# A change to a kernel

A Trainium2 kernel in Tile. Each change is traced through the code before it is run; then its result is given, and at the end why.

## The inputs

From the reference program:

~~~python
kernel_name = 'mk_adaln_ffn_d1_seqx_r4_c4f3bc'
~~~

The reference program's inputs, by name, type and shape:

~~~text
x: float32 [8, 256, 512]
cond_2048: float32 [8, 512]
L0_cond_W_ih: float32 [512, 1536]
L0_cond_W_hh: float32 [512, 1536]
L0_cond_b_ih: float32 [1536]
L0_cond_b_hh: float32 [1536]
L0_ffn_w_gate: float32 [512, 8]
L0_ffn_w_gate_up: float32 [8, 512, 512]
L0_ffn_w_down: float32 [8, 256, 512]
L0_ffn_w_sh_gate_up: float32 [512, 2048]
L0_ffn_w_sh_down: float32 [1024, 512]
~~~

## The kernel

This version passes the check below.

~~~python
from collections import deque
from contextlib import ExitStack
import concourse.bass as bass
import concourse.tile as tile
from concourse import mybir
from concourse.masks import make_identity, make_upper_triangular
from concourse._compat import with_exitstack
F32 = mybir.dt.float32
I32 = mybir.dt.int32
AF = mybir.ActivationFunctionType
ALU = mybir.AluOpType
AX = mybir.AxisListType
PSUM = bass.MemoryType.PSUM
P = 128
AHEAD = 2
TS = 16
SC = 4
NS = 2
NH = 4
WINDOWS = (8, 7)
@with_exitstack
def kernel_body(
    ctx: ExitStack,
    tc: tile.TileContext,
    x: bass.AP,
    h0: bass.AP,
    w_ih: bass.AP,
    w_hh: bass.AP,
    b_ih: bass.AP,
    b_hh: bass.AP,
    w_gate: bass.AP,
    w_gate_up: bass.AP,
    w_down: bass.AP,
    w_sh_gate_up: bass.AP,
    w_sh_down: bass.AP,
    out: bass.AP,
):
    nc = tc.nc
    B, T, D = x.shape
    G3 = w_ih.shape[1]
    E = w_gate.shape[1]
    IM = w_down.shape[1]
    ISH = w_sh_down.shape[0]
    NQ = D // P
    NB = T // TS
    NSH = ISH // IM
    NF = IM // P
    assert B * TS == P and D == 512 and G3 == 3 * D and IM == 256 and ISH % IM == 0
    ends = [sum(WINDOWS[: w + 1]) for w in range(len(WINDOWS))]
    assert ends[-1] < NB
    WT = max(WINDOWS) * P
    NT = (2 * WT - E) // P + E
    NM = WT // P
    n_tiles = [(2 * w * P - E) // P + E for w in WINDOWS]
    def window_of(k):
        return next((w for w, e in enumerate(ends) if k < e), None)
    const = ctx.enter_context(tc.tile_pool(name="const", bufs=1))
    wts = ctx.enter_context(tc.tile_pool(name="wts", bufs=1))
    up_pool = ctx.enter_context(tc.tile_pool(name="up", bufs=3))
    down_pool = ctx.enter_context(tc.tile_pool(name="down", bufs=4))
    xpool = ctx.enter_context(tc.tile_pool(name="xpool", bufs=4))
    one = ctx.enter_context(tc.tile_pool(name="one", bufs=1))
    state = ctx.enter_context(tc.tile_pool(name="state", bufs=1))
    two = ctx.enter_context(tc.tile_pool(name="two", bufs=2))
    three = ctx.enter_context(tc.tile_pool(name="three", bufs=2))
    kept = ctx.enter_context(tc.tile_pool(name="kept", bufs=2 * max(WINDOWS) + 2))
    dram = ctx.enter_context(tc.tile_pool(name="dram", bufs=1, space=bass.MemoryType.DRAM))
    ps_gru = ctx.enter_context(tc.tile_pool(name="ps_gru", bufs=1, space=PSUM))
    ps_mm = ctx.enter_context(tc.tile_pool(name="ps_mm", bufs=3, space=PSUM))
    ps_t = ctx.enter_context(tc.tile_pool(name="ps_t", bufs=2, space=PSUM))
    ps_o = ctx.enter_context(tc.tile_pool(name="ps_o", bufs=1, space=PSUM))
    ctx.enter_context(tc.manual_schedule())
    x_tiles = {}
    def load_x(k, queue=nc.sync):
        xt = xpool.tile([P, D], F32, tag="x", name=f"x_{k}")
        queue.dma_start(xt, x[:, k * TS : (k + 1) * TS, :])
        x_tiles[k] = xt
    load_x(0, nc.scalar)
    wih = wts.tile([P, NQ, G3], F32, name="wih")
    for g in range(3):
        nc.sync.dma_start(
            wih[:, :, g * D : (g + 1) * D],
            w_ih[:, g * D : (g + 1) * D].rearrange("(q p) n -> p q n", p=P),
        )
    bias = const.tile([P, G3], F32, name="bias")
    nc.gpsimd.dma_start(bias, b_ih.partition_broadcast(P))
    bias_h = up_pool.tile([P, 2 * D], F32, tag="wu", name="bias_h")
    nc.gpsimd.dma_start(bias_h, b_hh[0 : 2 * D].partition_broadcast(P))
    h = state.tile([P, NQ, 32], F32, name="h")
    nc.vector.memset(h, 0.0)
    h0v = h0.rearrange("b (q j i) -> b j q i", q=NQ, j=4)
    for j in range(4):
        nc.gpsimd.dma_start(h[32 * j : 32 * j + B], h0v[:, j])
    whh = wts.tile([P, NQ, G3], F32, name="whh")
    for q in range(NQ):
        nc.sync.dma_start(whh[:, q, :], w_hh[q * P : (q + 1) * P, :])
    load_x(1)
    wg = wts.tile([P, NQ, E], F32, name="wg")
    wsu = [wts.tile([P, NQ, 2, IM], F32, name=f"wsu_{c}") for c in range(NSH)]
    wsd = [wts.tile([P, NF, D], F32, name=f"wsd_{c}") for c in range(NSH)]
    def load_shared():
        nc.sync.dma_start(wg, w_gate.rearrange("(q p) e -> p q e", p=P))
        up = w_sh_gate_up.rearrange("(q p) (two c f) -> p q two c f", p=P, two=2, f=IM)
        down = w_sh_down.rearrange("(c f p) n -> c p f n", p=P, f=NF)
        for c in range(NSH):
            for two_i in range(2):
                nc.sync.dma_start(wsu[c][:, :, two_i, :], up[:, :, two_i, c, :])
            nc.sync.dma_start(wsd[c], down[c])
    ident = const.tile([P, P], F32, name="ident")
    make_identity(nc, ident)
    seeds = [const.tile([P, SC, 2 * P], F32, name=f"seeds_{i}") for i in range(NS)]
    seeds_n = const.tile([P, SC, P], F32, name="seeds_n")
    seed_hn = const.tile([P, P], F32, name="seed_hn")
    states = [const.tile([P, NQ, 32], F32, name=f"hT_{i}") for i in range(NH)]
    for st in [*seeds, seeds_n, seed_hn, *states]:
        nc.vector.memset(st, 0.0)
    tri = const.tile([P, P], F32, name="tri")
    make_upper_triangular(nc, tri, val=1.0, diag=False)
    ones = const.tile([P, P], F32, name="ones")
    nc.gpsimd.memset(ones, 1.0)
    before = const.tile([P, E, E], F32, name="before")
    upto = const.tile([P, E, E], F32, name="upto")
    nc.gpsimd.memset(before, 0.0)
    nc.gpsimd.memset(upto, 0.0)
    for e in range(E):
        if e:
            nc.gpsimd.memset(before[:, e, 0:e], 1.0)
        nc.gpsimd.memset(upto[:, e, 0 : e + 1], 1.0)
    def counting(name, step, n, channel=0, pool=const):
        i = pool.tile([P, n], I32, tag="wd" if pool is down_pool else f"{name}_i", name=f"{name}_i")
        nc.gpsimd.iota(i, [[step, n]], base=0, channel_multiplier=channel)
        f = pool.tile([P, n], F32, tag="wd" if pool is down_pool else name, name=name)
        nc.vector.tensor_copy(f, i)
        return f
    part = counting("part", 0, 1, channel=1)
    first_place = counting("first_place", WT, E)
    full = counting("full", P, NM)
    entry = const.tile([P, 2, 2], F32, name="entry")
    vacant = up_pool.tile([P, P, 2], F32, tag="wu", name="vacant")
    along = counting("along", 1, P, pool=down_pool)
    nc.vector.memset(vacant[:, :, 0], 0.0)
    nc.vector.tensor_scalar(vacant[:, :, 1], along, 2.0 * WT, None, ALU.add)
    for i in range(2):
        nc.vector.tensor_scalar(entry[:, i, 0:1], part, 1.0, None, ALU.add)
        nc.vector.tensor_scalar(entry[:, i, 1:2], part, float(i * WT), None, ALU.add)
    gi = const.tile([P, 4, 3, P], F32, name="gi")
    gi_dram = [dram.tile([P, 4, 3 * P], F32, name=f"gid_{i}") for i in range(2)]
    nc.vector.tensor_tensor(
        bias[:, 0 : 2 * D], bias[:, 0 : 2 * D], bias_h, ALU.add
    )
    b_hn = b_hh[2 * D : G3].rearrange("(q j i) -> j q i", q=NQ, j=4)
    for j in range(4):
        nc.gpsimd.dma_start(
            seed_hn[32 * j : 32 * j + B].rearrange("p (q i) -> p q i", i=32),
            b_hn[j].partition_broadcast(B),
        )
    windows = range(len(WINDOWS))
    rows = [dram.tile([1 + n * P, D], F32, name=f"rows_{w}") for w, n in enumerate(WINDOWS)]
    results = [dram.tile([2 * WT + P, D], F32, name=f"results_{w}") for w in windows]
    lists = [dram.tile([E * NM + 1, P, 2], F32, name=f"list_{w}") for w in windows]
    none = up_pool.tile([1, D], F32, tag="wu", name="none")
    nc.gpsimd.memset(none, 0.0)
    for w in windows:
        nc.gpsimd.dma_start(rows[w][0:1, :], none)
        nc.gpsimd.dma_start(lists[w][:, :, :], vacant[0 : E * NM + 1])
    ps_rz = ps_gru.tile([P, 2 * P], F32, name="ps_rz")
    ps_n = ps_gru.tile([P, P], F32, name="ps_n")
    for ps in (ps_rz, ps_n):
        n = ps.shape[-1]
        nc.tensor.matmul(ps, seeds[0][:, 0, 0:P], seeds[0][:, 0, 0:n], start=True, stop=True)
    xT_of = {}
    def transpose_x(k):
        ps = ps_t.tile([P, NQ, P], F32, tag="tp", name=f"xTp_{k}")
        for q in range(NQ):
            nc.tensor.transpose(ps[:, q, :], x_tiles[k][:, q * P : (q + 1) * P], ident)
        xT = two.tile([P, NQ, P], F32, tag="xT", name=f"xT_{k}", bufs=1)
        nc.scalar.copy(xT, ps)
        xT_of[k] = xT
    def project(k, g):
        box = {}
        def piece(q):
            if q == 0:
                box["ps"] = ps_mm.tile([P, D], F32, tag="mm", name=f"gip_{k}_{g}")
            ps = box["ps"]
            nc.tensor.matmul(
                ps,
                xT_of[k][:, q, :],
                wih[:, q, g * D : (g + 1) * D],
                start=(q == 0),
                stop=(q == NQ - 1),
            )
            if q < NQ - 1:
                return
            nc.vector.tensor_tensor(
                gi[:, :, g, :].rearrange("p j (q i) -> p j q i", i=32),
                ps.rearrange("p (q j i) -> p j q i", j=4, i=32),
                bias[:, g * D : (g + 1) * D].rearrange("p (q j i) -> p j q i", j=4, i=32),
                ALU.add,
            )
            if g == 2:
                nc.sync.dma_start(
                    gi_dram[k % 2].rearrange("p j n -> p (j n)"),
                    gi.rearrange("p j a n -> p (j a n)"),
                )
                projected.add(k)
        return [(MM, lambda q=q: piece(q)) for q in range(NQ)]
    projected = set()
    def load_seeds(c):
        k, o = divmod(c * SC, TS)
        assert k in projected
        src = gi_dram[k % 2].rearrange("(b t) j n -> b j t n", t=TS)
        for j in range(4):
            to = slice(32 * j, 32 * j + B)
            nc.sync.dma_start(seeds_n[to], src[:, j, o : o + SC, 2 * P : 3 * P])
            nc.sync.dma_start(seeds[c % NS][to], src[:, j, o : o + SC, 0 : 2 * P])
        turned = two.tile([P, SC, NQ, 32], F32, tag="nT", name=f"nT_{c}")
        nT_of[c] = turned
    def turn_seeds(c):
        nc.vector.transpose(
            nT_of[c].rearrange("p t q b -> p (t q b)"), seeds_n.rearrange("p t a -> p (t a)")
        )
    nT_of = {}
    def open_gates(n, part):
        c, t = divmod(n, SC)
        if part == 0:
            nc.scalar.copy(ps_rz, seeds[c % NS][:, t, 0 : 2 * P])
        else:
            nc.scalar.copy(ps_n, seed_hn)
    whh_v = whh.rearrange("p q (a j i) -> p q a j i", j=4, i=32)
    hc_of = {}
    def step(n):
        k, t = divmod(n, TS)
        c, ts = divmod(n, SC)
        hT, new = states[n % NH], states[(n + 1) % NH][:, :, 0:B]
        for ps, lo, hi in ((ps_rz, 0, 2 * NQ), (ps_n, 2 * NQ, 3 * NQ)):
            for q in range(NQ):
                for j in range(4):
                    nc.tensor.matmul(
                        ps[32 * j : 32 * (j + 1), :].rearrange("p (a i) -> p a i", i=32),
                        hT[:, q, :],
                        whh_v[:, q, lo:hi, j, :],
                        start=False,
                        stop=(q == NQ - 1),
                        skip_group_check=True,
                    )
        gT = state.tile([P, 2 * NQ, 32], F32, tag="gT", name=f"gT_{n}")
        nc.vector.transpose(gT.rearrange("p a b -> p (a b)"), ps_rz)
        rz = state.tile([P, 2 * NQ, B], F32, tag="rz", name=f"rz_{n}")
        nc.scalar.activation(rz, gT[:, :, 0:B], AF.Sigmoid)
        if n + 1 < T:
            open_gates(n + 1, 0)
        gn = state.tile([P, NQ, 32], F32, tag="gn", name=f"gn_{n}")
        nc.vector.transpose(gn.rearrange("p a b -> p (a b)"), ps_n)
        nt = state.tile([P, NQ, B], F32, tag="nt", name=f"nt_{n}")
        nc.vector.tensor_tensor(nt, gn[:, :, 0:B], rz[:, 0:NQ, :], ALU.mult)
        nc.vector.tensor_tensor(nt, nT_of[c][:, ts, :, 0:B], nt, ALU.add)
        nn = state.tile([P, NQ, B], F32, tag="nn", name=f"nn_{n}")
        nc.scalar.activation(nn, nt, AF.Tanh)
        if n + 1 < T:
            open_gates(n + 1, 1)
        omz = state.tile([P, NQ, B], F32, tag="omz", name=f"omz_{n}")
        nc.vector.tensor_scalar(omz, rz[:, NQ:, :], -1.0, 1.0, ALU.mult, ALU.add)
        zh = state.tile([P, NQ, B], F32, tag="zh", name=f"zh_{n}")
        nc.vector.tensor_tensor(zh, rz[:, NQ:, :], hT[:, :, 0:B], ALU.mult)
        nc.vector.tensor_tensor(nn, omz, nn, ALU.mult)
        nc.vector.tensor_tensor(new, nn, zh, ALU.add)
        if t == 0:
            hc_of[k] = two.tile([P, NQ, P], F32, tag="hc", name=f"hc_{k}")
        nc.gpsimd.tensor_copy(
            hc_of[k].rearrange("p q (b t) -> p q b t", t=TS)[:, :, :, t], new
        )
    MM, TR = 0.86, 0.12
    lg_of, rank_of, chosen, weight_of, comb_of = {}, {}, {}, {}, {}
    places_of, count_of = {}, {}
    def choose(k):
        hc = hc_of[k]
        ps = ps_mm.tile([P, E], F32, tag="mm", name=f"lgp_{k}")
        for q in range(NQ):
            nc.tensor.matmul(ps, hc[:, q, :], wg[:, q, :], start=(q == 0), stop=(q == NQ - 1))
        lg = two.tile([P, E], F32, tag="lg", name=f"lg_{k}")
        nc.scalar.copy(lg, ps)
        lg_of[k] = lg
    def order_experts(k):
        lg = lg_of[k]
        of_j = lg.unsqueeze(1).broadcast_to([P, E, E])
        of_e = lg.unsqueeze(2).broadcast_to([P, E, E])
        gt = two.tile([P, E, E], F32, tag="gt", name=f"gt_{k}", bufs=1)
        eq = two.tile([P, E, E], F32, tag="eq", name=f"eq_{k}", bufs=1)
        nc.vector.tensor_tensor(gt, of_j, of_e, ALU.is_gt)
        nc.vector.tensor_tensor(eq, of_j, of_e, ALU.is_equal)
        nc.vector.tensor_tensor(eq, eq, before, ALU.mult)
        nc.vector.tensor_tensor(gt, gt, eq, ALU.add)
        rank = two.tile([P, E], F32, tag="rank", name=f"rank_{k}")
        nc.vector.tensor_reduce(rank, gt, AX.X, ALU.add)
        rank_of[k] = rank
    def weigh(k):
        lg, rank = lg_of.pop(k), rank_of.pop(k)
        ch = two.tile([P, 2, E], F32, tag="ch", name=f"ch_{k}")
        for i in range(2):
            nc.vector.tensor_scalar(ch[:, i, :], rank, float(i), None, ALU.is_equal)
        chosen[k] = ch
        gap8 = two.tile([P, E], F32, tag="gap8", name=f"gap8_{k}")
        nc.vector.tensor_tensor(gap8, ch[:, 0, :], ch[:, 1, :], ALU.subtract)
        nc.vector.tensor_tensor(gap8, gap8, lg, ALU.mult)
        gap = two.tile([P, 1], F32, tag="gap", name=f"gap_{k}")
        nc.vector.tensor_reduce(gap, gap8, AX.X, ALU.add)
        w2 = kept.tile([P, 2], F32, tag="w2", name=f"w2_{k}")
        nc.scalar.activation(w2[:, 0:1], gap, AF.Sigmoid)
        nc.scalar.activation(w2[:, 1:2], gap, AF.Sigmoid, scale=-1.0)
        weight_of[k] = w2
    def combine_weights(k):
        ch, w2 = chosen.pop(k), weight_of.pop(k)
        comb = two.tile([P, E], F32, tag="comb", name=f"comb_{k}", bufs=1)
        nc.vector.tensor_scalar(comb, ch[:, 0, :], w2[:, 0:1], None, ALU.mult)
        nc.vector.scalar_tensor_tensor(comb, ch[:, 1, :], w2[:, 1:2], comb, ALU.mult, ALU.add)
        comb_of[k] = comb
    def give_places(k):
        w = window_of(k)
        ch = chosen.pop(k)
        any_ = two.tile([P, E], F32, tag="any", name=f"any_{k}")
        nc.vector.tensor_tensor(any_, ch[:, 0, :], ch[:, 1, :], ALU.add)
        new = w not in count_of
        if new:
            count_of[w] = two.tile([P, E], F32, tag="count", name=f"count_{w}")
        ps = ps_mm.tile([P, E], F32, tag="mm", name=f"posp_{k}")
        nc.tensor.matmul(ps, tri, any_, start=True, stop=new)
        if not new:
            nc.tensor.matmul(ps, ones, count_of[w], start=False, stop=True)
        place = two.tile([P, E], F32, tag="place", name=f"place_{k}")
        nc.vector.tensor_tensor(place, ps, first_place, ALU.add)
        nc.vector.tensor_tensor(ch, ch, place.unsqueeze(1).broadcast_to([P, 2, E]), ALU.mult)
        plf = two.tile([P, 2], F32, tag="plf", name=f"plf_{k}")
        nc.vector.tensor_reduce(plf, ch, AX.X, ALU.add)
        pl = two.tile([P, 2], I32, tag="pl", name=f"pl_{k}")
        nc.vector.tensor_copy(pl, plf)
        said = two.tile([P, 2, 2], F32, tag="said", name=f"said_{k}")
        nc.vector.tensor_scalar(said, entry, float(first_token(k)), None, ALU.add)
        places_of[k] = pl, said
        if new:
            nc.vector.tensor_copy(count_of[w], any_)
        else:
            nc.vector.tensor_tensor(count_of[w], count_of[w], any_, ALU.add)
    def first_token(k):
        w = window_of(k)
        return (k - ends[w] + WINDOWS[w]) * P
    def send_rows(k):
        w, f = window_of(k), first_token(k)
        hc = hc_of[k]
        pl, said = places_of.pop(k)
        for i in range(2):
            nc.gpsimd.indirect_dma_start(
                out=lists[w].rearrange("r p v -> (r p) v"),
                out_offset=bass.IndirectOffsetOnAxis(ap=pl[:, i : i + 1], axis=0),
                in_=said[:, i, :],
                in_offset=None,
            )
        ps = ps_t.tile([P, D], F32, tag="tp", name=f"hrp_{k}")
        for q in range(NQ):
            nc.tensor.transpose(ps[:, q * P : (q + 1) * P], hc[:, q, :], ident)
        hr = two.tile([P, D], F32, tag="y", name=f"hr_{k}")
        nc.scalar.copy(hr, ps)
        nc.sync.dma_start(rows[w][1 + f : 1 + f + P, :], hr)
    steer_of, rows_of, laid = {}, {}, {}
    def small(shape, tag, w, dtype=F32, bufs=1):
        return two.tile([P, *shape], dtype, tag=tag, name=f"{tag}_{w}", bufs=bufs)
    def lay_tiles(w, part_no):
        if part_no == 0:
            ps = ps_mm.tile([P, E], F32, tag="mm", name=f"cntp_{w}")
            nc.tensor.matmul(ps, ones, count_of[w], start=True, stop=True)
            cnt = small([E], "cnt", w)
            nc.vector.tensor_copy(cnt, ps)
            laid["cnt"] = cnt
        elif part_no == 1:
            cnt = laid["cnt"]
            more = small([E, NM], "more", w)
            nc.vector.tensor_tensor(
                more,
                cnt.unsqueeze(2).broadcast_to([P, E, NM]),
                full.unsqueeze(1).broadcast_to([P, E, NM]),
                ALU.is_gt,
            )
            nt = small([E], "nte", w)
            nc.vector.tensor_reduce(nt, more, AX.X, ALU.add)
            ee = small([E, E], "ee", w)
            nc.vector.tensor_tensor(ee, upto, nt.unsqueeze(1).broadcast_to([P, E, E]), ALU.mult)
            cum = small([E], "cum", w)
            nc.vector.tensor_reduce(cum, ee, AX.X, ALU.add)
            laid.update(nt=nt, cum=cum)
        elif part_no == 2:
            past = small([E], "past", w)
            nc.vector.tensor_scalar(past, laid["cum"], part, None, ALU.is_le)
            ex = small([1], "ex", w)
            nc.vector.tensor_reduce(ex, past, AX.X, ALU.add)
            nc.vector.tensor_tensor(past, past, laid["nt"], ALU.mult)
            no = small([1], "no", w)
            nc.vector.tensor_reduce(no, past, AX.X, ALU.add)
            nc.vector.tensor_tensor(no, part, no, ALU.subtract)
            nc.vector.scalar_tensor_tensor(no, ex, float(NM), no, ALU.mult, ALU.add)
            at = small([1], "at", w, I32)
            nc.vector.tensor_scalar(at, no, float(E * NM), None, ALU.min)
            got = small([P, 2], "listed", w)
            nc.gpsimd.indirect_dma_start(
                out=got.rearrange("i p v -> i (p v)"),
                out_offset=None,
                in_=lists[w].rearrange("r p v -> r (p v)"),
                in_offset=bass.IndirectOffsetOnAxis(ap=at, axis=0),
            )
            laid.update(ex=ex, got=got)
        elif part_no == 3:
            spread = small([NT], "spread", w)
            nc.vector.tensor_scalar(
                spread, ident[:, 0:NT], laid["ex"], None, ALU.mult
            )
            ps = ps_mm.tile([P, NT], F32, tag="mm", name=f"exp_{w}")
            nc.tensor.matmul(ps, ones, spread, start=True, stop=True)
            steer = small([NT], "steer", w, I32, bufs=2)
            nc.vector.tensor_scalar(steer, ps, float(E - 1), None, ALU.min)
            steer_of[w] = steer
        else:
            ps = ps_t.tile([P, 2, P], F32, tag="tp", name=f"listp_{w}")
            for v in range(2):
                nc.tensor.transpose(ps[:, v, :], laid["got"][:, :, v], ident)
            ix = small([2, NT], "ix", w, I32, bufs=2)
            nc.vector.tensor_copy(ix, ps[:, :, 0:NT])
            rows_of[w] = ix
            laid.clear()
    po_of = {}
    def gated(ps, act, weight=None):
        nc.scalar.activation(act, ps[:, 0:IM], AF.Sigmoid)
        if weight is None:
            nc.vector.tensor_tensor(act, ps[:, 0:IM], act, ALU.mult)
        else:
            nc.vector.scalar_tensor_tensor(act, ps[:, 0:IM], weight, act, ALU.mult, ALU.mult)
        nc.vector.tensor_tensor(act, ps[:, IM : 2 * IM], act, ALU.mult)
    def unit(name, box, lhs, w_up, w_down_, weight, done, before_=None):
        def up(q):
            if q == 0:
                box["ps"] = ps_mm.tile([P, 2 * IM], F32, tag="mm", name=f"gu_{name}")
            nc.tensor.matmul(box["ps"], lhs(q), w_up(q), start=(q == 0), stop=(q == NQ - 1))
            if q == NQ - 1:
                act = three.tile([P, IM], F32, tag="act", name=f"act_{name}")
                gated(box["ps"], act, weight and weight())
                box["act"] = act
        def turn():
            ps = ps_t.tile([P, NF, P], F32, tag="tp", name=f"actTp_{name}")
            for f in range(NF):
                nc.tensor.transpose(ps[:, f, :], box["act"][:, f * P : (f + 1) * P], ident)
            actT = two.tile([P, NF, P], F32, tag="actT", name=f"actT_{name}")
            nc.scalar.copy(actT, ps)
            box["actT"] = actT
        def down(f):
            done(f, box["actT"][:, f, :], w_down_(f))
        return (
            [(NQ * TR, before_)] if before_ else [],
            [(MM, lambda q=q: up(q)) for q in range(NQ)],
            [(NF * TR, turn)],
            [(MM, lambda f=f: down(f)) for f in range(NF)],
        )
    def into_block(k, order, n):
        def done(f, lhs, rhs):
            if order == 0 and f == 0:
                po_of[k] = ps_o.tile([P, D], F32, tag="po", name=f"po_{k}")
            last = order == n - 1 and f == NF - 1
            nc.tensor.matmul(po_of[k], lhs, rhs, start=(order == 0 and f == 0), stop=last)
            if last:
                xt = x_tiles.pop(k)
                nc.vector.tensor_tensor(xt, po_of.pop(k), xt, ALU.add)
                if window_of(k) is None:
                    store(k, xt)
                else:
                    sum_dram[k] = dram.tile([P, D], F32, name=f"sum_{k}")
                    nc.sync.dma_start(sum_dram[k][:, :], xt)
        return done
    sum_dram = {}
    def store(k, xt):
        nc.sync.dma_start(out[:, k * TS : (k + 1) * TS, :], xt)
    def shared_unit(k, c, n):
        return unit(
            f"s{c}_{k}",
            {},
            lambda q: hc_of[k][:, q, :],
            lambda q: wsu[c][:, q].rearrange("p two f -> p (two f)"),
            lambda f: wsd[c][:, f, :],
            None,
            into_block(k, c, n),
        )
    def dense_unit(k, e, n):
        box = {}
        def fetch():
            box["wu"] = up_pool.tile([P, NQ, 2 * IM], F32, tag="wu", name=f"wue_{e}")
            box["wd"] = down_pool.tile([P, NF, D], F32, tag="wd", name=f"wde_{e}")
            nc.sync.dma_start(box["wu"], w_gate_up[e].rearrange("(q p) n -> p q n", p=P))
            nc.sync.dma_start(box["wd"], w_down[e].rearrange("(f p) n -> p f n", p=P))
        fetches.append((box, fetch))
        return unit(
            f"e{e}_{k}",
            box,
            lambda q: hc_of[k][:, q, :],
            lambda q: box["wu"][:, q, :],
            lambda f: box["wd"][:, f, :],
            lambda: comb_of[k][:, e : e + 1],
            into_block(k, NSH + e, n),
            before_=lambda: next_fetch(box),
        )
    fetches = deque()
    def next_fetch(box=None):
        if box is not None:
            assert fetches[0][0] is box, "order of units"
            fetches.popleft()
        for n, (b, f) in enumerate(list(fetches)[:AHEAD]):
            if "wu" not in b:
                f()
            if n == 0 and "rows" in b:
                b.pop("rows")()
    def tile_unit(w, i):
        box = {}
        def fetch_rows():
            box["xr"] = two.tile([P, D], F32, tag="xr", name=f"xr_{w}_{i}")
            nc.gpsimd.indirect_dma_start(
                out=box["xr"],
                out_offset=None,
                in_=rows[w][:, :],
                in_offset=bass.IndirectOffsetOnAxis(ap=rows_of[w][:, 0, i : i + 1], axis=0),
            )
        box["rows"] = fetch_rows
        def fetch():
            box["wu"] = up_pool.tile([P, NQ, 2 * IM], F32, tag="wu", name=f"wut_{w}_{i}")
            box["wd"] = down_pool.tile([P, NF, D], F32, tag="wd", name=f"wdt_{w}_{i}")
            e = nc.values_load(
                steer_of[w][0:1, i : i + 1],
                engines=(mybir.EngineType.SP,),
                min_val=0,
                max_val=E - 1,
            )
            nc.sync.dma_start(
                box["wu"],
                w_gate_up[bass.ds(e, 1)].rearrange("o (q p) n -> p (o q) n", p=P),
            )
            nc.sync.dma_start(
                box["wd"],
                w_down[bass.ds(e, 1)].rearrange("o (f p) n -> p (o f) n", p=P),
            )
        def before_():
            ps = ps_t.tile([P, NQ, P], F32, tag="tp", name=f"xrTp_{w}_{i}")
            for q in range(NQ):
                nc.tensor.transpose(ps[:, q, :], box["xr"][:, q * P : (q + 1) * P], ident)
            xrT = one.tile([P, NQ, P], F32, tag="xrT", name=f"xrT_{w}_{i}")
            nc.scalar.copy(xrT, ps)
            box["xrT"] = xrT
            next_fetch(box)
        def done(f, lhs, rhs):
            if f == 0:
                box["y"] = ps_mm.tile([P, D], F32, tag="mm", name=f"yp_{w}_{i}")
            nc.tensor.matmul(box["y"], lhs, rhs, start=(f == 0), stop=(f == NF - 1))
            if f == NF - 1:
                y = two.tile([P, D], F32, tag="y", name=f"y_{w}_{i}")
                nc.vector.tensor_copy(y, box["y"])
                nc.gpsimd.indirect_dma_start(
                    out=results[w][:, :],
                    out_offset=bass.IndirectOffsetOnAxis(
                        ap=rows_of[w][:, 1, i : i + 1], axis=0
                    ),
                    in_=y,
                    in_offset=None,
                )
        fetches.append((box, fetch))
        return unit(
            f"t{i}_{w}",
            box,
            lambda q: box["xrT"][:, q, :],
            lambda q: box["wu"][:, q, :],
            lambda f: box["wd"][:, f, :],
            None,
            done,
            before_=before_,
        )
    def collect(k):
        box = {}
        def gather():
            box["x"] = two.tile([P, D], F32, tag="sum", name=f"sumx_{k}", bufs=1)
            nc.sync.dma_start(box["x"], sum_dram[k][:, :])
            w, f = window_of(k), first_token(k)
            for i in range(2):
                box[i] = one.tile([P, D], F32, tag=f"got{i}", name=f"got{i}_{k}")
                nc.sync.dma_start(box[i], results[w][i * WT + f : i * WT + f + P, :])
        def add():
            xt, w2 = box["x"], weight_of.pop(k)
            for i in range(2):
                nc.vector.scalar_tensor_tensor(
                    xt, box[i], w2[:, i : i + 1], xt, ALU.mult, ALU.add
                )
            store(k, xt)
        return gather, add
    queue = deque()
    pipe = []
    def feed(stages):
        for u in list(pipe):
            queue.extend(u.pop(0))
            if not u:
                pipe.remove(u)
        if stages is not None:
            before_, up, turn, down = stages
            queue.extend(before_)
            queue.extend(up)
            pipe.append([turn, down])
    FIRST = object()
    def fill():
        while queue:
            queue.popleft()[1]()
    later = deque()
    def then(work):
        queue.append((0.0, work))
    transpose_x(0)
    for g in range(3):
        for _, work in project(0, g):
            work()
    nc.vector.transpose(states[0].rearrange("p q b -> p (q b)"), h.rearrange("p q i -> p (q i)"))
    for c in range(NS):
        load_seeds(c)
        if c == 0:
            turn_seeds(0)
    for part_no in range(2):
        open_gates(0, part_no)
    load_shared()
    tiles = deque()
    for k in range(NB):
        at = {}
        if k + 1 < NB:
            at[0] = [lambda k=k: transpose_x(k + 1)]
        if k > 0:
            at.setdefault(0, []).append(lambda k=k: choose(k - 1))
            for s, f in enumerate((order_experts, weigh, give_places, send_rows)):
                at[s + 1] = [lambda f=f, k=k: f(k - 1)]
        opens = k in ends
        if opens:
            w = ends.index(k)
            for s in range(5):
                at[s + 4] = at.get(s + 4, []) + [lambda w=w, s=s: lay_tiles(w, s)]
            at[9] = [next_fetch]
            last = k + (WINDOWS[w + 1] if w + 1 < len(WINDOWS) else 1)
            assert not tiles
            tiles.extend(tile_unit(w, i) for i in range(n_tiles[w]))
            dense = [dense_unit(NB - 1, e, NSH + E) for e in range(E)] if last == NB else []
        n_now = -(-len(tiles) // (last - k)) if tiles else 0
        mine = [tiles.popleft() for _ in range(n_now)]
        others = [project(k + 1, g) for g in range(3)] if k + 1 < NB else []
        if k > 0:
            others += [shared_unit(k - 1, c, NSH) for c in range(NSH)]
        order = list(others)
        for i, m in enumerate(mine):
            at_ = len(order) if opens else (i + 1) * len(others) // (len(mine) + 1) + i
            order.insert(at_, m)
        for u in order:
            if opens and mine and u is mine[0]:
                queue.append((0.0, FIRST))
            if isinstance(u, list):
                queue.extend(u)
            else:
                feed(u)
        if mine and not tiles:
            for _ in range(2):
                feed(None)
            for kk in range(ends[w] - WINDOWS[w], ends[w]):
                then(lambda kk=kk: later.extend(collect(kk)))
        over = 0.0
        for t in range(TS):
            n = k * TS + t
            step(n)
            if (n + 1) % SC == 0 and n + 1 < T:
                turn_seeds((n + 1) // SC)
                if (n + 1) // SC + NS - 1 < T // SC:
                    load_seeds((n + 1) // SC + NS - 1)
            if t == TS - 4 and k + 2 < NB:
                load_x(k + 2)
            if later:
                later.popleft()()
            for work in at.get(t, ()):
                work()
            left = max(1, (TS if k else TS - SC - 1) - t)
            room = sum(cost for cost, _ in queue) / left - over
            while queue and room > 0.5 * MM:
                cost, work = queue[0]
                if work is FIRST:
                    if t < 11:
                        break
                else:
                    work()
                    room -= cost
                queue.popleft()
            over = max(-room, 0.0) * (left > 1)
        fill()
    k = NB - 1
    choose(k)
    order_experts(k)
    weigh(k)
    combine_weights(k)
    for u in [*(shared_unit(k, c, NSH + E) for c in range(NSH)), *dense, None, None]:
        if later:
            later.popleft()()
        feed(u)
        fill()
    assert not later and not fetches and not pipe
_INS = [
    "x", "cond_2048", "L0_cond_W_ih", "L0_cond_W_hh", "L0_cond_b_ih", "L0_cond_b_hh",
    "L0_ffn_w_gate", "L0_ffn_w_gate_up", "L0_ffn_w_down", "L0_ffn_w_sh_gate_up", "L0_ffn_w_sh_down",
]
_OUTS = [((8, 256, 512), "float32")]
def kernel(**inputs):
    import numpy as _np
    import concourse.bacc as _bacc
    import concourse.tile as _tile
    from concourse import mybir as _mybir
    from concourse.bass_utils import run_bass_kernel_spmd as _run
    nc = _bacc.Bacc("TRN2", target_bir_lowering=False, num_devices=1)
    arrays, args = {}, []
    for name in _INS:
        a = _np.ascontiguousarray(inputs[name])
        arrays[f"in_{name}_dram"] = a
        args.append(nc.dram_tensor(f"in_{name}_dram", a.shape, _mybir.dt.from_np(a.dtype), kind="ExternalInput").ap())
    for i, (shape, dtype) in enumerate(_OUTS):
        dt = _mybir.dt.from_np(_np.dtype(dtype))
        args.append(nc.dram_tensor(f"out_{i}_dram", shape, dt, kind="ExternalOutput").ap())
    with _tile.TileContext(nc) as tc:
        kernel_body(tc, *args)
    r = _run(nc, [arrays], core_ids=[0])
    return r.results[0]["out_0_dram"]
~~~

## The check

Each version is built for the chip and then run in the instruction-level simulator with its race detector on. The run must end, and the outputs must be finite and agree with the reference within bounds. A version can fail by a data race, a semaphore race, a deadlock, NaN or inf, wrong values, a read of memory that it has not written, or a refusal by the build. The simulator fills memory that was never written with NaN and refuses most reads of bytes that still belong to an earlier tile. Tile gives a tile its slot at its first write; tiles of one tag take their slots in the order in which the code first writes them, while other ready work may be reordered; a deadlock over slots is found when the kernel is built.

## Change 1, to the kernel above

~~~diff
--- before.py
+++ after.py
@@ -12,7 +12,6 @@
 AX = mybir.AxisListType
 PSUM = bass.MemoryType.PSUM
 P = 128
-AHEAD = 2
 TS = 16
 SC = 4
 NS = 2
@@ -144,7 +143,13 @@
         nc.vector.tensor_scalar(entry[:, i, 0:1], part, 1.0, None, ALU.add)
         nc.vector.tensor_scalar(entry[:, i, 1:2], part, float(i * WT), None, ALU.add)
     gi = const.tile([P, 4, 3, P], F32, name="gi")
-    gi_dram = [dram.tile([P, 4, 3 * P], F32, name=f"gid_{i}") for i in range(2)]
+    gi_dram = [
+        [
+            dram.tile([4, B, TS, P], F32, name=f"gid_n_{i}"),
+            dram.tile([4, B, TS, 2 * P], F32, name=f"gid_rz_{i}"),
+        ]
+        for i in range(2)
+    ]
     nc.vector.tensor_tensor(
         bias[:, 0 : 2 * D], bias[:, 0 : 2 * D], bias_h, ALU.add
     )
@@ -197,23 +202,24 @@
                 bias[:, g * D : (g + 1) * D].rearrange("p (q j i) -> p j q i", j=4, i=32),
                 ALU.add,
             )
-            if g == 2:
-                nc.sync.dma_start(
-                    gi_dram[k % 2].rearrange("p j n -> p (j n)"),
-                    gi.rearrange("p j a n -> p (j a n)"),
-                )
-                projected.add(k)
+            if g > 0:
+                to = gi_dram[k % 2][g % 2].rearrange("j b t n -> (b t) j n")
+                if g == 1:
+                    nc.sync.dma_start(to.rearrange("p j (a n) -> p j a n", a=2), gi[:, :, 0:2, :])
+                else:
+                    nc.sync.dma_start(to, gi[:, :, 2, :])
+                    projected.add(k)
         return [(MM, lambda q=q: piece(q)) for q in range(NQ)]
     projected = set()
     def load_seeds(c):
         k, o = divmod(c * SC, TS)
         assert k in projected
-        src = gi_dram[k % 2].rearrange("(b t) j n -> b j t n", t=TS)
-        for j in range(4):
-            to = slice(32 * j, 32 * j + B)
-            nc.sync.dma_start(seeds_n[to], src[:, j, o : o + SC, 2 * P : 3 * P])
-            nc.sync.dma_start(seeds[c % NS][to], src[:, j, o : o + SC, 0 : 2 * P])
-        turned = two.tile([P, SC, NQ, 32], F32, tag="nT", name=f"nT_{c}")
+        steps = slice(o, o + SC)
+        for tile_, src in zip((seeds_n, seeds[c % NS]), gi_dram[k % 2]):
+            nc.sync.dma_start(
+                tile_.rearrange("(j r) s a -> j r s a", r=32)[:, 0:B], src[:, :, steps, :]
+            )
+        turned = two.tile([P, SC, NQ, 32], F32, tag="nT", name=f"nT_{c}", bufs=1)
         nT_of[c] = turned
     def turn_seeds(c):
         nc.vector.transpose(
@@ -270,7 +276,7 @@
             hc_of[k].rearrange("p q (b t) -> p q b t", t=TS)[:, :, :, t], new
         )
     MM, TR = 0.86, 0.12
-    lg_of, rank_of, chosen, weight_of, comb_of = {}, {}, {}, {}, {}
+    lg_of, rank_of, chosen, any_of, weight_of, comb_of = {}, {}, {}, {}, {}, {}
     places_of, count_of = {}, {}
     def choose(k):
         hc = hc_of[k]
@@ -299,6 +305,9 @@
         for i in range(2):
             nc.vector.tensor_scalar(ch[:, i, :], rank, float(i), None, ALU.is_equal)
         chosen[k] = ch
+        any_ = two.tile([P, E], F32, tag="any", name=f"any_{k}")
+        nc.vector.tensor_tensor(any_, ch[:, 0, :], ch[:, 1, :], ALU.add)
+        any_of[k] = any_
         gap8 = two.tile([P, E], F32, tag="gap8", name=f"gap8_{k}")
         nc.vector.tensor_tensor(gap8, ch[:, 0, :], ch[:, 1, :], ALU.subtract)
         nc.vector.tensor_tensor(gap8, gap8, lg, ALU.mult)
@@ -317,8 +326,7 @@
     def give_places(k):
         w = window_of(k)
         ch = chosen.pop(k)
-        any_ = two.tile([P, E], F32, tag="any", name=f"any_{k}")
-        nc.vector.tensor_tensor(any_, ch[:, 0, :], ch[:, 1, :], ALU.add)
+        any_ = any_of.pop(k)
         new = w not in count_of
         if new:
             count_of[w] = two.tile([P, E], F32, tag="count", name=f"count_{w}")
@@ -405,14 +413,12 @@
                 in_=lists[w].rearrange("r p v -> r (p v)"),
                 in_offset=bass.IndirectOffsetOnAxis(ap=at, axis=0),
             )
-            laid.update(ex=ex, got=got)
+            spread = small([NT], "spread", w)
+            nc.vector.tensor_scalar(spread, ident[:, 0:NT], ex, None, ALU.mult)
+            laid.update(spread=spread, got=got)
         elif part_no == 3:
-            spread = small([NT], "spread", w)
-            nc.vector.tensor_scalar(
-                spread, ident[:, 0:NT], laid["ex"], None, ALU.mult
-            )
             ps = ps_mm.tile([P, NT], F32, tag="mm", name=f"exp_{w}")
-            nc.tensor.matmul(ps, ones, spread, start=True, stop=True)
+            nc.tensor.matmul(ps, ones, laid["spread"], start=True, stop=True)
             steer = small([NT], "steer", w, I32, bufs=2)
             nc.vector.tensor_scalar(steer, ps, float(E - 1), None, ALU.min)
             steer_of[w] = steer
@@ -503,11 +509,11 @@
             before_=lambda: next_fetch(box),
         )
     fetches = deque()
-    def next_fetch(box=None):
+    def next_fetch(box=None, ahead=1):
         if box is not None:
             assert fetches[0][0] is box, "order of units"
             fetches.popleft()
-        for n, (b, f) in enumerate(list(fetches)[:AHEAD]):
+        for n, (b, f) in enumerate(list(fetches)[:ahead]):
             if "wu" not in b:
                 f()
             if n == 0 and "rows" in b:
@@ -544,7 +550,7 @@
             ps = ps_t.tile([P, NQ, P], F32, tag="tp", name=f"xrTp_{w}_{i}")
             for q in range(NQ):
                 nc.tensor.transpose(ps[:, q, :], box["xr"][:, q * P : (q + 1) * P], ident)
-            xrT = one.tile([P, NQ, P], F32, tag="xrT", name=f"xrT_{w}_{i}")
+            xrT = two.tile([P, NQ, P], F32, tag="xrT", name=f"xrT_{w}_{i}")
             nc.scalar.copy(xrT, ps)
             box["xrT"] = xrT
             next_fetch(box)
@@ -592,17 +598,16 @@
             store(k, xt)
         return gather, add
     queue = deque()
-    pipe = []
+    under_way = {"up": None, "turn": None}
     def feed(stages):
-        for u in list(pipe):
-            queue.extend(u.pop(0))
-            if not u:
-                pipe.remove(u)
-        if stages is not None:
-            before_, up, turn, down = stages
-            queue.extend(before_)
-            queue.extend(up)
-            pipe.append([turn, down])
+        last, oldest = under_way["up"], under_way["turn"]
+        ups = last[1] if last else []
+        queue.extend(stages[0] if stages else [])
+        queue.extend(ups[: NQ // 2])
+        queue.extend(oldest[2] if oldest else [])
+        queue.extend(ups[NQ // 2 :])
+        queue.extend(oldest[3] if oldest else [])
+        under_way.update(up=stages, turn=last)
     FIRST = object()
     def fill():
         while queue:
@@ -625,18 +630,20 @@
     tiles = deque()
     for k in range(NB):
         at = {}
+        def when(t, cost, work):
+            at.setdefault(t, []).append((cost, work))
         if k + 1 < NB:
-            at[0] = [lambda k=k: transpose_x(k + 1)]
+            when(0, 0.65, lambda k=k: transpose_x(k + 1))
         if k > 0:
-            at.setdefault(0, []).append(lambda k=k: choose(k - 1))
-            for s, f in enumerate((order_experts, weigh, give_places, send_rows)):
-                at[s + 1] = [lambda f=f, k=k: f(k - 1)]
+            steps_ = ((choose, 0.95), (order_experts, 0), (weigh, 0), (give_places, 0.9), (send_rows, 0.9))
+            for t, (f, cost) in enumerate(steps_):
+                when(t, cost, lambda f=f, k=k: f(k - 1))
         opens = k in ends
         if opens:
             w = ends.index(k)
             for s in range(5):
-                at[s + 4] = at.get(s + 4, []) + [lambda w=w, s=s: lay_tiles(w, s)]
-            at[9] = [next_fetch]
+                when(s + 4, 0.4, lambda w=w, s=s: lay_tiles(w, s))
+            when(9, 0, lambda: next_fetch(ahead=2))
             last = k + (WINDOWS[w + 1] if w + 1 < len(WINDOWS) else 1)
             assert not tiles
             tiles.extend(tile_unit(w, i) for i in range(n_tiles[w]))
@@ -674,10 +681,12 @@
                 load_x(k + 2)
             if later:
                 later.popleft()()
-            for work in at.get(t, ()):
+            for _, work in at.get(t, ()):
                 work()
             left = max(1, (TS if k else TS - SC - 1) - t)
-            room = sum(cost for cost, _ in queue) / left - over
+            later_on = sum(cost for s, pieces in at.items() if s >= t for cost, _ in pieces)
+            room = (sum(cost for cost, _ in queue) + later_on) / left - over
+            room -= sum(cost for cost, _ in at.get(t, ()))
             while queue and room > 0.5 * MM:
                 cost, work = queue[0]
                 if work is FIRST:
@@ -699,7 +708,7 @@
             later.popleft()()
         feed(u)
         fill()
-    assert not later and not fetches and not pipe
+    assert not later and not fetches and not any(under_way.values())
 _INS = [
     "x", "cond_2048", "L0_cond_W_ih", "L0_cond_W_hh", "L0_cond_b_ih", "L0_cond_b_hh",
     "L0_ffn_w_gate", "L0_ffn_w_gate_up", "L0_ffn_w_down", "L0_ffn_w_sh_gate_up", "L0_ffn_w_sh_down",
~~~

### Trace

1. Hunks, in order.
- `AHEAD` goes; `next_fetch` takes `ahead=1`, and the opening call uses `ahead=2` (tags wu, wd, xr).
- `gi_dram` becomes two DRAM tiles per parity, written at g == 1 (r and z) and g == 2 (n).
- `load_seeds` uses two DMAs instead of eight; tag nT gets `bufs=1`.
- `any_` moves from `give_places` to `weigh`; `spread` moves from lay_tiles part 3 to part 2.
- `xrT` moves from pool `one` (1 slot) to `two` (2 slots).
- `feed` becomes a three-stage pipeline: before_(u), up(u-1) in halves around turn(u-2), then down(u-2). It touches, among others, tags mm, tp, act, actT, hc, x, po, y, wu, wd and xrT.
- The `at` pieces carry costs, and `room` subtracts them.
- The final assert reads `under_way`.

2. gi_dram. Is each seed element where it was? At g == 1, `to` is `gi_dram[k%2][1]`, shape [4,B,TS,256], viewed as (b t) j n, and `gi[:, :, 0:2, :]` fills it as a=2, n=128. At g == 2, index 0 receives `gi[:, :, 2, :]`. `load_seeds` zips (seeds_n, seeds) with [n, rz], so the pairing agrees. The destination `(j r) s a -> j r s a` cut to [:, 0:B] has a second dim that steps partitions. The Trainium skill warns that an SBUF-side DMA pattern whose non-leading dim steps whole partitions mis-addresses, with later steps taken inside the row. Here both leading dims (j by 32 rows, r by 1 row) step partitions. Whether the builder or simulator treats this as that warned case is not settled by the printed lines. It remains a possible fault, to be ranked below one that follows from issue order alone.

3. nT with one slot. `load_seeds` only calls tile(); the first write is `turn_seeds(c)` on Vector, at the end of chunk c-1, after that chunk's last `nT_of[c]` read on the same engine. Every reader of the old tile is written earlier. Closed by the call position `if (n + 1) % SC == 0`.

4. `any_of`. `weigh` runs at t=2 and `give_places` pops at t=3. The last block calls `weigh` without a pop, which only leaves a dict entry. `spread` reads `ex`, written just above in part 2, and part 3 reads `laid["spread"]` before `laid.clear()`. Closed.

5. Fetches. before_(u) pops u and fetches u+1. wu(u+1), with 3 slots, waits for wu(u-2), whose ups were queued at feed(u-1). wd(u+1), with 4 slots, waits for wd(u-3), whose down was also queued at feed(u-1). At the opening, tiles 0 and 1 get weights and tile 0 gets rows; before_(0) then fetches rows for tile 1. xrT(u) waits for xrT(u-2), read by ups queued at feed(u-1). Closed by the order inside `feed`.

6. SBUF growth: xrT adds 4·128·4 = 2048 bytes per partition, and nT gives back 4·4·32·4 = 2048. The tile sizes otherwise stay the same, so the total does not rise.

7. mm has 3 slots. Between the halves of one up lies only one turn (0.24 of cost), so few other mm tiles can open there. down(u-2) opens its mm tile after the up has ended with its `gated` reads. No mm tile three places later is seen to open before an open one finishes.

8. hc has 2 slots, tag "hc" in `two`. When are the last reads of hc_{k-1} now written? In the old `feed(u)`, up(u) was queued at once, so all `shared_unit(k-1, c)` ups were emitted in block k before `fill()`. In the new one, `ups = last[1] if last else []` queues only the previous unit's ups. The last feed of block k leaves its own unit's ups in `under_way["up"]`, and `fill()` empties only `queue`.

9. By hand, with no tiles (k=1..7). Block 1: three projects, then feed(s0_0), ..., feed(s_last_0). The last feed queues the ups of the unit before it, or nothing if NSH is 1. The four ups of s_last_0, which read `hc_of[0][:, q, :]`, stay unqueued when block 1 ends. Block 2, t=0, n=32: `if t == 0: hc_of[k] = two.tile(...)`, then `nc.gpsimd.tensor_copy(hc_of[2]..., new)`. This is the third hc tile with two slots, so its first write needs hc_0 released, which needs those four ups.

10. Can the PE reach those ups while the Pool copy waits? In block 2 the queue starts with `project(3, g)`, 12 pieces, and only then comes feed(s0_1) with the held ups, as pieces 13, 14 and, after a turn, 15, 16. Taking NSH = 4 gives 36 pieces, about 31, plus turns about 1 and timed costs 3.4, some 35.4 over 16 steps. Through t=4, 5/16 of it is 11; less 3.4 of timed work that leaves about 7.7, or 9 pieces. A smaller NSH gives fewer. The held ups come later than step 5.

11. Does the recurrence need Pool before then? The Pool copy of n=32 reads states[33 % 4] = states[1]. Step 36 writes `new` into states[37 % 4] = states[1], so Vector must wait for that Pool copy. Step 37's matmuls read states[1] and stand on PE before piece 13. The loop closes: Pool copy n=32 waits for hc_0's release; the release waits for the PE ups; on PE these stand behind step 37's matmuls; these wait for Vector's `new` of step 36; that waits for the Pool copy n=32. Matmuls start and complete in program order by the Trainium skill, which allows only LDWEIGHTS to be pulled ahead. The body runs under `tc.manual_schedule()`, so the written order is taken as each engine's order; its rules are not printed.

12. Could something free hc_0 otherwise? The old code had no such reader past its block. Tag hc keeps the default `bufs=2` in the after version, and no hunk touches it. The question does not close.

13. The x tag, with 4 slots: load_x(4) at k=2, t=12 needs x_0 released, which follows the down of s_last_0. With NSH = 4 that is about piece 24, and about 26 are emitted before t=12, so this is narrow but closes. With fewer shared units the SP load would stand ahead of the x_0 store and add another cycle.

14. Final drain. Two `feed(None)` calls empty `under_way`: the first moves the unit to "turn", the second emits its turn and down. The assert holds.

15. Ranking. The hc cycle arises in block 2 of every build that follows the written order, before any output exists, and a slot cycle is found while building. The partition-stepping seed DMA in step 2 is possible but less settled. The forecast is a deadlock over the hc slots.

Verdict before the run: it deadlocks (chance of passing: 9 in 100).

### Result

The version deadlocked.

~~~text
DeadlockException: Deadlock detected!
Tile hc_2_2184 (needed by I-2185, InstTensorCopy from kernel.py::275) is waiting for a slot of tag 'hc' of pool 'two' (bufs=2); all of that tag's slots are held by hc_0_331, hc_1_1209.
If the tiles on a line above must be live at the same time, raise bufs= for their tag or give some of them another tag.
  line 732, in kernel: with _tile.TileContext(nc) as tc:
~~~

## Trying a fix

Steps 8 to 11 found this fault. The message's `hc_2_2184`, wanted by the Pool copy I-2185 at line 275, stands for block 2; `hc_0_331` and `hc_1_1209` hold both slots, since the last shared unit's ups are held in `under_way["up"]`. A repair can queue them within their own block.

~~~diff
--- before.py
+++ after.py
@@ -670,4 +670,8 @@
             for kk in range(ends[w] - WINDOWS[w], ends[w]):
                 then(lambda kk=kk: later.extend(collect(kk)))
+        if under_way["up"]:
+            before_, up, turn, down = under_way["up"]
+            queue.extend(up)
+            under_way["up"] = (before_, [], turn, down)
         over = 0.0
         for t in range(TS):
~~~

Each block now ends with every up that reads its hc tile written before `fill()` returns, so the third hc tile finds a free slot with `bufs=2` and no SBUF is added. `act` then holds at most two open tiles, which fit. The emptied list keeps ups from running twice. Left over are the x slots, with about 17.7 of cost before the down against 23 emitted if NSH is 4, and the seed DMA of step 2, which the deadlock may have hidden. Chance of passing: 77 in 100.

The patched version was refused by the build.

~~~text
ValueError: I-258: the build refuses the DMA traced at kernel.py:219. Dim 1 of its destination access pattern on seeds_n_140, [[16384, 4], [512, 8], [1, 512]] ([step, count] in elements), steps 1 partition, but only dim 0's step may select partitions of SB. Step partitions in dim 0 only: reorder the other side of the copy instead, or issue one DMA for each step of dim 1.
  line 738, in kernel: r = _run(nc, [arrays], core_ids=[0])
~~~

### A second try, on top of the first

The run shows that the first fault is gone: no hc slot is reported, and the build now refuses a DMA that the deadlock had hidden. It is the one in `load_seeds`, at line 219, which step 2 of the trace left open. The destination `tile_.rearrange("(j r) s a -> j r s a", r=32)[:, 0:B]` gives `[[16384, 4], [512, 8], [1, 512]]` on `seeds_n_140`. A row of `seeds_n` is 4 times 128, or 512 elements, so dim 0 steps 32 partitions and dim 1 steps one. Change 1 brought this in by folding the loop over `j` into one DMA. The `seeds` tiles go through the same line and have the same slip. A repair must let dim 0 alone walk the B partitions, so one DMA per `j` on each tile, from the new DRAM tiles, mends both.

~~~diff
--- before.py
+++ after.py
@@ -217,7 +217,6 @@
         steps = slice(o, o + SC)
         for tile_, src in zip((seeds_n, seeds[c % NS]), gi_dram[k % 2]):
-            nc.sync.dma_start(
-                tile_.rearrange("(j r) s a -> j r s a", r=32)[:, 0:B], src[:, :, steps, :]
-            )
+            for j in range(4):
+                nc.sync.dma_start(tile_[32 * j : 32 * j + B], src[j, :, steps, :])
         turned = two.tile([P, SC, NQ, 32], F32, tag="nT", name=f"nT_{c}", bufs=1)
         nT_of[c] = turned
~~~

Each destination is now `tile_[32 * j : 32 * j + B]`, 8 partitions by 4 steps by the row, the shape that the passing kernel used, and `src[j, :, steps, :]` has the same three dims in the same order. The values match the old ones, and no tile is added. The SP queue carries eight seed DMAs per chunk, as before change 1. What remains is a later fault that the refusal hid, such as a race. Chance of passing: 86 in 100.

The patched version passed the check.

The run confirms that both refusals are gone together; the first hunk alone was refused, the second was not run alone, and the patched version was not run on a chip. The patch cures both faults. It gives up a part of the change, the two seed DMAs per chunk, which are eight again. In a block's last unit, the turn of the unit before no longer stands between the halves of its ups. The first try's 17.7 of cost already counts the down itself; about 16.0 stands before it.

## Why change 1 failed

Two rules decide the case. By the stated slot rule, a third tile of a two-slot tag needs an earlier one released, so every reader of that one must be able to run first. Before the change, the old `feed` queued a unit's own up matmuls at once, and they were emitted within the block.

The second rule comes from the build's refusal, and the Trainium skill's page on DMA states the same: only dim 0 of an SBUF-side DMA pattern may select partitions, apart from a destination walked through a DGE shape register. The loop over `j`, with `to = slice(32 * j, 32 * j + B)`, kept to it before the change.

On a chip. The build stops while the instructions are being ordered, so no program exists and nothing reaches a chip.

The trace in hindsight. Steps 8 to 11 decided the first result, and they hold. Steps 10 and 13 took `NSH` = 4, which is `ISH // IM` = 1024 // 256 by the printed shapes. Step 10's result holds for a smaller value too but not for every larger one, since each added shared unit raises the pieces emitted per step; step 13's fails for a smaller value, as the step says. Step 11 rested on manual scheduling keeping the written order, which the result supports. Step 2's doubt was a second real fault: once the deadlock was gone, the build refused the seed DMA. The patched version passes with one DMA per `j`. Ranking that doubt below the cycle was right, since the slot deadlock was reported first.

To carry over. When a software pipeline delays a unit's reads by one call, check at each block boundary whether the last unit's reads can run without waiting for work that needs the slot they hold, and count that tag's slots. When several DMAs are folded into one, check that only dim 0 of the SBUF side steps partitions.
